# Linear-attention cross-attention block followed by a top-2 mixture of experts

A Trainium2 kernel in raw Bass, and a series of changes to it. Each change is traced through the code, then its result is given.

The kernel handles 16 tiles of 128 rows in passes: keys and values, queries and attention, then output projection, layer norm and gating, and last the expert products. Each engine runs its own program, and semaphore counts alone tie the engines together. In `step3` the work is pipelined: each step `t` serves several tiles, from `t` back to `t - 8`, and most buffers have two slots chosen by parity. The tensor engine writes the logits to `lg_ps`, and the vector engine takes the top values and indices from them and stores them in `choice_v` and `choice_i`. After `step3` the vector engine builds the routing from those two buffers.

## The inputs

The reference program's inputs, by name, type and shape:

~~~text
x: float32 [4, 512, 256]
ctx_1024: float32 [4, 512, 256]
mask_BxS2_ff1: float32 [4, 512]
L0_xattn_wq: float32 [256, 256]
L0_xattn_wk: float32 [256, 256]
L0_xattn_wv: float32 [256, 256]
L0_xattn_ln_gamma: float32 [256]
L0_xattn_ln_beta: float32 [256]
L0_xattn_dense_w: float32 [256, 256]
L0_xattn_dense_b: float32 [256]
L0_ffn_gate_w: float32 [8, 256]
L0_ffn_w1: float32 [8, 1024, 256]
L0_ffn_w2: float32 [8, 256, 1024]
~~~

## The kernel

This version passes the check below. Parts that the changes do not touch are left out, as marked.

~~~python
from contextlib import ExitStack
import concourse.bass as bass
import numpy as np
from concourse import mybir
F32 = mybir.dt.float32
F16 = mybir.dt.float16
I32 = mybir.dt.int32
U32 = mybir.dt.uint32
ALU = mybir.AluOpType
ACT = mybir.ActivationFunctionType
AX = mybir.AxisListType
P = 128
B, S, D = 4, 512, 256
N = B * S
DC = D // P
H, DH = 16, 16
HPC = P // DH
E, F, TOPK = 8, 1024, 2
FC = F // P
NT = N // P
NH = S // H
NLT = P // NH
TPB = S // P
ST = N * TOPK // P + E - 1
UNIT = D * F // P
VA = P + 2
KVW = P + HPC
NORM1, NORM2 = 2.0 ** 11, 2.0 ** 15
GATE_UP = 2.0 ** 12
PAD = N
EPS_IN, EPS_LN, EPS_K = 1e-5, 1e-6, 1e-6
CONSTS = {}
# ... lines 33 to 38 left out
CW = _at
# ... lines 40 to 42 left out
    def put(name, value):
        a, b = CONSTS[name]
        c[:, a:b] = value
# ... lines 46 to 60 left out
def build(nc, xq, xr, ctxT, maskT, wq, wkv, wd, gamma, beta, gbT, bd, gw, w1, w2, consts, out):
    x2_rows = nc.dram_tensor("x2_rows", [N + P, 2 * D], F16).ap()
    with ExitStack() as stack:
        def sb(name, shape, dt=F32):
            return stack.enter_context(nc.sbuf_tensor(name, shape, dt))
        def sem(name):
            return stack.enter_context(nc.semaphore(name))
        bank = [stack.enter_context(nc.psum_tensor(f"bank{i}", [P, 512], F32)) for i in range(8)]
# ... lines 69 to 72 left out
        wd_sb = sb("wd_sb", [P, DC, D])
        gw_sb = sb("gw_sb", [P, DC, E])
        gamma_sb = sb("gamma_sb", [P, D])
        beta_sb = sb("beta_sb", [P, D])
        gbT_sb = sb("gbT_sb", [P, 2, DC])
        vgb_sb = sb("vgb_sb", [P, 2, DC, P])
        vgamma_sb, vbeta_sb = vgb_sb[:, 0], vgb_sb[:, 1]
        w_sq = sb("w_sq", [P, 2 * E])
        w_root = sb("w_root", [P, 2 * E])
        w_scale = sb("w_scale", [P, 2 * E])
        unscale = sb("unscale", [P, E])
        bd_sb = sb("bd_sb", [1, D])
        c_sb = sb("c_sb", [P, CW])
        def const(name):
            a, b = CONSTS[name]
            return c_sb[:, a:b]
        ident = const("ident")
        x_sb = sb("x_sb", [P, NT, D])
        mask_sb = sb("mask_sb", [P, NT])
        masks_sb = sb("masks_sb", [P, NT, 2])
        ctx_sb = x_sb[:, 0:TPB, :].rearrange("p t (c n) -> p t c n", c=DC)
        kv_stat = sb("kv_stat", [P, 2, 2, 6])
        kv_mv = sb("kv_mv", [P, 2, 2, 2])
        kv_std = sb("kv_std", [P, 2, 2])
        kv_sc = sb("kv_sc", [P, 2, 2, 2])
# ... lines 98 to 110 left out
        def place(k):
            return w_sb[:, k + 1:k + 3].rearrange("p a (t d) -> p (a t) d", d=D)
        xq_sb = place(E + 2)
        att_sb = place(E + 4)
        heads_sb = place(E + 6)
        work = sb("work", [P, 9, 2, D])
        xn_sb, xT_sb, qn_sb, qr_sb, qpT_sb, head_sb, aT_sb, on_sb, x2T_sb = (work[:, i] for i in range(9))
        squares = work[:, 0:4].rearrange("p i a d -> p (i a d)")
        x1_sb, x2_sb = wkv_sb[:, 0].rearrange("p (a d) -> p a d", a=2), wkv_sb[:, 1].rearrange("p (a d) -> p a d", a=2)
        x2p_sb = vgb_sb[:, :, :, :].rearrange("p a c n -> p a (c n)").bitcast(F16)
        z_sb = sb("z_sb", [P, 2, H])
        stat = {k: sb(f"stat_{k}", [P, 2, 6]) for k in "qor"}
        mv = {k: sb(f"mv_{k}", [P, 2, 2]) for k in "qor"}
        std = {k: sb(f"std_{k}", [P, 2, 1]) for k in "qor"}
        rs = {k: sb(f"rs_{k}", [P, 2, 1]) for k in "qor"}
        nmr = {k: sb(f"nmr_{k}", [P, 2, 1]) for k in "qor"}
        lg_sb = sb("lg_sb", [P, 2, E])
        top_v = sb("top_v", [P, 2, 8])
        top_i = sb("top_i", [P, 2, 8], U32)
        carved = [0]
        def carve(*shape):
            size = int(np.prod(shape))
            a = carved[0]
            carved[0] += size
            names = "abc"[:len(shape)]
            spread = " ".join(names)
            return work1[:, a:a + size].rearrange(f"p ({spread}) -> p {spread}", **dict(zip(names, shape)))
        onehot = carve(TOPK * NT, E).rearrange("p (k t) e -> p k t e", k=TOPK)
        choice_v, choice_i = carve(TOPK, NT), carve(TOPK, NT)
        picked = carve(TOPK * NT, E)
        chosen = carve(NT, E)
        totT, incl, tiles_cmp, base = (carve(E, NT) for _ in range(4))
# ... lines 143 to 168 left out
        slot_scale = carve(ST)
        def lent(a, n, dt=F16):
            return x_sb[:, a:a + 2 * n].rearrange("p (u n) d -> p u (n d)", u=2).bitcast(dt)
        hT_sb, xg_sb, gT_sb, y_sb = lent(0, 2), lent(8, 1), lent(10, 1), lent(12, 1, F32)
# ... lines 173 to 197 left out
        xq_in, xstat_done, xmv_done, xmvcopy_done, xstd_done, xrs_done = (
            sem(n) for n in ("xq_in", "xstat_done", "xmv_done", "xmvcopy_done", "xstd_done", "xrs_done"))
        spread_in = [sem(f"spread_in{i}") for i in range(B)]
        xn_done, xTps_done, xT_done, q_done, qn_done, relu_q = (
            sem(n) for n in ("xn_done", "xTps_done", "xT_done", "q_done", "qn_done", "relu_q"))
        qTps_done, qpT_done, attps_done, den_done, z_done, att_done = (
            sem(n) for n in ("qTps_done", "qpT_done", "attps_done", "den_done", "z_done", "att_done"))
        head_done = sem("head_done")
        aTps_done, aT_done, o_done, on_done, ogamma_done, og_done = (
            sem(n) for n in ("aTps_done", "aT_done", "o_done", "on_done", "ogamma_done", "og_done"))
        x1_done, x2_done, x2Tps_done, x2T_done, lgps_done = (
            sem(n) for n in ("x1_done", "x2_done", "x2Tps_done", "x2T_done", "lgps_done"))
        x2hi_done, x2lo_done = sem("x2hi_done"), sem("x2lo_done")
        x1_stored, x2_stored = ([sem(f"{n}{i}") for i in range(2)] for n in ("x1_stored", "x2_stored"))
        lg_done, topv_done, topi_done, choicev_done, choicei_done = (
            sem(n) for n in ("lg_done", "topv_done", "topi_done", "choicev_done", "choicei_done"))
        stat_done = {k: sem(f"stat_done_{k}") for k in "qor"}
        mv_done = {k: sem(f"mv_done_{k}") for k in "qor"}
        std_done = {k: sem(f"std_done_{k}") for k in "qor"}
        rs_done = {k: sem(f"rs_done_{k}") for k in "qor"}
        nmr_done = {k: sem(f"nmr_done_{k}") for k in "qor"}
        slot_step, chosen_done, within_done, total_done, gdiff_done, gexp_done = (
            sem(n) for n in ("slot_step", "chosen_done", "within_done", "total_done", "gdiff_done", "gexp_done"))
        spread_done, slots_done, exp_done, slot_done, gate_done = (
            sem(n) for n in ("spread_done", "slots_done", "exp_done", "slot_done", "gate_done"))
        zero_done, zero_stored = sem("zero_done"), sem("zero_stored")
        gathered = [sem(f"gathered{i}") for i in range(2)]
        grow_done, row_done, gTps_done, gT_done, hps_done = (
# ... lines 226 to 230 left out
        SMALL, LATE = 3, 5
        def wait(eng, s, count):
            if not isinstance(count, int) or count > 0:
                eng.wait_ge(s, count)
        def plain(eng, *needs):
            eng.wait_ge(consts_in, 16)
            for s, count in needs:
                wait(eng, s, count)
        def live(t, n):
            return not isinstance(t, int) or 0 <= t < n
        def col(t):
            return bass.DynSlice(t, 1)
        def behind(t, u, k):
            return t - k, (u - k) % TPB
        def batch_of(t, u):
            return t // TPB if isinstance(t, int) else (t - u) // TPB
        def unit(k):
            return w_sb[:, col(k + 1)].rearrange("p a n -> p (a n)")
        def split(k):
            both = w_sb[:, col(k)].rearrange("p a n -> p (a n)").bitcast(F16)
            return both[:, 0:UNIT], both[:, UNIT:2 * UNIT]
        HALF = UNIT // 2
        CONV2, CONV3 = 3, 9
        SQ3 = CONV3 - 2
        SPLIT = 2 * (2 * E - 2)
        def pass1(eng, step):
            for t in range(TPB):
                step(t, t)
            with eng.Fori(1, B) as b:
                for u in range(TPB):
                    step(b * TPB + u, u)
            for t in range(NT, NT + 4):
                step(t, t % TPB)
        def pass23(eng, step, lag):
            first = lag + 2
            for t in range(first):
                step(t, t % 2)
            with eng.Fori(first // 2, NT // 2) as i:
                for u in range(2):
                    step(i * 2 + u, u)
            for t in range(NT, NT + lag):
                step(t, t % 2)
# ... lines 273 to 282 left out
        def _(sp):
# ... lines 284 to 292 left out
            with sp.Fori(1, B) as b:
                for u in range(TPB):
                    t = b * TPB + u
                    sp.wait_ge(kv_done, t - (TPB - 1))
                    sp.dma_start(ctx_sb[:, u], ctxT[:, col(t)].rearrange("p a c n -> p (a c) n")).then_inc(ctx_in[u], 16)
                sp.wait_ge(xq_in, b * 16)
                here = bass.DynSlice(b * TPB, TPB)
                sp.dma_start(xq_sb[:, here], xq[:, here]).then_inc(xq_in, 16)
            for dst, src in ((wq_sb[:, :, :], wq), (gbT_sb[:, :, :], gbT), (wd_sb[:, :, :], wd), (gw_sb[:, :, :], gw),
                             (bd_sb[:, :], bd)):
                sp.dma_start(dst, src).then_inc(late_in, 16)
            sp.wait_ge(zero_done, 1)
            sp.dma_start(x2_rows[N:N + P, :], zero_sb[:, :].bitcast(F16)).then_inc(zero_stored, 16)
            sp.dma_start(out[N:N + P, :], zero_sb[:, :]).then_inc(zero_stored, 16)
            sp.wait_ge(kv_done, NT)
            sp.dma_start(x_sb[:, :, :], xr).then_inc(x_in, 16)
            def spread(b):
                sp.wait_ge(att_done, (b + 1) * TPB)
                for i in range(NLT):
                    sp.dma_start(heads_sb[b * NH:(b + 1) * NH, i::NLT, :],
                                 att_sb[i * NH:(i + 1) * NH, b * TPB:(b + 1) * TPB]).then_inc(spread_in[b], 16)
            for e in (0, 1):
                sp.dma_start(unit(E + e), w2[:, e]).then_inc(w2_in[e], 16)
            for b in range(B):
                if b == B - 1:
                    sp.wait_ge(xTps_done, NT)
                    for e in (2, 3):
                        sp.dma_start(unit(E + e), w2[:, e]).then_inc(w2_in[e], 16)
                spread(b)
            for b in range(B):
                sp.wait_ge(spread_in[b], 16 * NLT)
            for e in (4, 5):
                sp.dma_start(unit(E + e), w2[:, e]).then_inc(w2_in[e], 16)
            def step(t, u):
                s, us = t - 4, u
                if live(s, NT):
                    wait(sp, x1_done, s + 1)
                    sp.dma_start(out[bass.DynSlice(s * P, P), :], x1_sb[:, us]).then_inc(x1_stored[us], 16)
                s, us = t - 7, (u - 7) % 2
                if live(s, NT):
                    wait(sp, x2lo_done, s + 1)
                    sp.dma_start(x2_rows[bass.DynSlice(s * P, P), :], x2p_sb[:, us]).then_inc(x2_stored[us], 16)
                if isinstance(t, int) and t == NT + 1:
                    sp.wait_ge(head_done, NT)
# ... lines 337 to 340 left out
        def _(pe):
            def transpose(dst, src, chunks, done, eye=ident):
                for c in range(chunks):
                    last = nc.tensor.transpose(dst[:, c * P:(c + 1) * P], src[:, c * P:(c + 1) * P], eye)
                last.then_inc(done, 1)
            def add_squares(a, b):
                pe.wait_ge(sq_done, b + 1)
                nc.tensor.matmul(total_sq[a, b][:, 0:b - a], const("ones"), w_sq[:, a:b],
                                 start=True, stop=True).then_inc(sqsum_done, 1)
# ... lines 350 to 370 left out
            pe.wait_ge(consts_in, 16)
            pe.wait_ge(late_in, 16 * LATE)
            def step2(t, u):
                s, us = t - 4, u
                if live(s, NT):
                    wait(pe, qn_done, s + 1)
                    wait(pe, relu_q, s * DC)
                    transpose(qT_ps, qn_sb[:, us], DC, qTps_done)
                s, us = t - 1, (u - 1) % 2
                if live(s, NT):
                    if isinstance(s, int) and s == 1:
                        pe.wait_ge(vn_done, NT)
                    wait(pe, xT_done, s + 1)
                    wait(pe, qn_done, s - 1)
                    for c in range(DC):
                        last = nc.tensor.matmul(q_ps[us][:, 0:D], xT_sb[:, us, c * P:(c + 1) * P], wq_sb[:, c, :],
                                                start=(c == 0), stop=(c == DC - 1))
                    last.then_inc(q_done, 1)
                s, us = t - 5, (u - 5) % 2
                if live(s, NT):
                    b = s // TPB
                    wait(pe, kvbd_done, (b + 1) * DC)
                    wait(pe, kvsum_done, (b + 1) * DC)
                    wait(pe, qpT_done, s + 1)
                    wait(pe, att_done, s)
                    batch = kvbd[:, col(b)].rearrange("p a c n -> p (a c) n")
                    for c in range(DC):
                        last = nc.tensor.matmul(att_ps[:, c * KVW:(c + 1) * KVW], qpT_sb[:, us, c * P:(c + 1) * P],
                                                batch[:, c, :], start=True, stop=True)
                    last.then_inc(attps_done, 1)
                if live(t, NT):
                    wait(pe, xn_done, t + 1)
                    wait(pe, xT_done, t)
                    transpose(xT_ps, xn_sb[:, u], DC, xTps_done)
                if isinstance(t, int) and t == CONV2 - 1:
                    add_squares(0, E)
            pass23(pe, step2, LAG2)
            pe.wait_ge(kvbd_done, DC * B)
            def step3(t, u):
                s, us = t - 6, u
                if live(s, NT):
                    wait(pe, x2_done, s + 1)
                    wait(pe, x2T_done, s)
                    transpose(x2T_ps, x2_sb[:, us], DC, x2Tps_done)
                if live(t, NT):
                    wait(pe, head_done, t + 1)
                    wait(pe, aT_done, t)
                    transpose(aT_ps, head_sb[:, u], DC, aTps_done)
                s, us = t - 7, (u - 7) % 2
                if live(s, NT):
                    wait(pe, x2T_done, s + 1)
                    wait(pe, lg_done, s)
                    for c in range(DC):
                        last = nc.tensor.matmul(lg_ps[:, 0:E], x2T_sb[:, us, c * P:(c + 1) * P], gw_sb[:, c, :],
                                                start=(c == 0), stop=(c == DC - 1))
                    last.then_inc(lgps_done, 1)
                s, us = t - 1, (u - 1) % 2
                if live(s, NT):
                    wait(pe, aT_done, s + 1)
                    wait(pe, on_done, s - 1)
                    for c in range(DC):
                        nc.tensor.matmul(o_ps[us][:, 0:D], aT_sb[:, us, c * P:(c + 1) * P], wd_sb[:, c, :],
                                         start=(c == 0), stop=False)
                    nc.tensor.matmul(o_ps[us][:, 0:D], const("ones")[0:1, :], bd_sb[0:1, :],
                                     start=False, stop=True).then_inc(o_done, 1)
                if isinstance(t, int) and t == CONV3 - 1:
                    add_squares(E, 2 * E - 2)
            pass23(pe, step3, LAG3)
            pe.wait_ge(chosen_done, 1)
            flat = chosen[:, :, :].rearrange("p t e -> p (t e)")
            nc.tensor.matmul(within_ps[:, 0:NT * E], const("tri"), flat, start=True, stop=True).then_inc(within_done, 1)
            nc.tensor.matmul(total_ps[:, 0:NT * E], const("ones"), flat, start=True, stop=True).then_inc(total_done, 1)
            add_squares(2 * E - 2, 2 * E)
            for k in range(TOPK * NT):
                if k % NT == 0:
                    pe.wait_ge(spread_done, k // NT + 1)
                last = nc.tensor.matmul(slots_ps[:, 0:3 * ST], in_row[:, k, :], carry[:, k].rearrange("p a s -> p (a s)"),
                                        start=(k == 0), stop=(k == TOPK * NT - 1))
            last.then_inc(slots_done, 1)
            pe.wait_ge(exp_done, 1)
# ... lines 451 to 453 left out
            def rows_T(j, par):
                wait(pe, gathered[par], (j - par) * 8 + 16)
                wait(pe, gT_done, j)
                transpose(gT_ps, xg_sb[:, par], 2 * DC, gTps_done, ident16[:, :])
            def expert(j, layer):
                e = pe.value_load(exp_i[0:1, col(j)], min_val=0, max_val=E - 1)
                return split(layer * E + e)
# ... lines 461 to 501 left out
        def _(act):
            def norm(dst, src, r, m, done):
                nc.scalar.activation(dst, src, ACT.Identity, bias=m, scale=r).then_inc(done, 1)
            def root(k, s, us, eps):
                wait(act, mv_done[k], s + 1)
                nc.scalar.activation(std[k][:, us], mv[k][:, us, 1:2], ACT.Sqrt, bias=const(eps)).then_inc(std_done[k], 1)
            def sum_squares(k, before, need, count, dst=squares):
                plain(act, (need, count), (sq_done, before))
                nc.scalar.activation(dst, unit(k), ACT.Square, accum_out=w_sq[:, col(k)]).then_inc(sq_done, 1)
            def roots(a, b, parts):
                act.wait_ge(sqsum_done, parts)
                nc.scalar.activation(w_root[:, a:b], total_sq[a, b][:, 0:b - a], ACT.Sqrt).then_inc(root_done, 1)
            def leading(k, half, count, scaled=False):
# ... lines 515 to 518 left out
                else:
                    plain(act, (wlo_done, count - half))
                    nc.scalar.activation(split(k)[0][:, a:b], unit(k)[:, a:b], ACT.Copy,
                                         scale=w_scale[:, col(k)]).then_inc(whi_done, 1)
            act.wait_ge(consts_in, 16)
            def step1(t, u):
                par = u % 2
                if live(t, NT):
# ... lines 527 to 529 left out
                    nc.scalar.activation(kv_std[:, par], kv_mv[:, par, :, 1], ACT.Sqrt,
                                         bias=const("eps_ln")).then_inc(kvstd_done, 1)
                s, us = t - 1, (u - 1) % TPB
                par = us % 2
# ... lines 534 to 550 left out
                if live(t, NT):
                    a, b = u % 2 * HALF, (u % 2 + 1) * HALF
                    act.dma_start(unit(e)[:, a:b], w1[:, col(e)].rearrange("p a n -> p (a n)")[:, a:b]).then_inc(w1_in[odd], 16)
            pass1(act, step1)
            act.wait_ge(late_in, 16 * LATE)
            act.wait_ge(xmvcopy_done, B)
            nc.scalar.activation(x_std[:, :], x_mv[:, :, 1], ACT.Sqrt, bias=const("eps_in")).then_inc(xstd_done, 1)
            def step2(t, u):
                s, us = t - 1, (u - 1) % 2
                if live(s, NT):
                    wait(act, xTps_done, s + 1)
                    nc.scalar.copy(xT_sb[:, us], xT_ps[:, 0:D]).then_inc(xT_done, 1)
                s, us = t - 3, (u - 3) % 2
                if live(s, NT):
                    wait(act, nmr_done["q"], s + 1)
                    norm(qn_sb[:, us], q_ps[us][:, 0:D], rs["q"][:, us], nmr["q"][:, us], qn_done)
                s, us = t - 4, u
                if live(s, NT):
                    wait(act, qTps_done, s + 1)
                    wait(act, qpT_done, s - 1)
                    for c in range(DC):
                        nc.scalar.activation(qr_sb[:, us, c * P:(c + 1) * P], qT_ps[:, c * P:(c + 1) * P], ACT.Relu,
                                             bias=gbT_sb[:, 1, c:c + 1], scale=gbT_sb[:, 0, c:c + 1]).then_inc(relu_q, 1)
                s, us = t - 2, u
                if live(s, NT):
                    root("q", s, us, "eps_ln")
                if isinstance(t, int) and t == CONV2 - 1:
                    sum_squares(E - 1, E, w1_in[1], 16 * E, w_sb[:, 0])
                    roots(0, E, 1)
                if isinstance(t, int) and t == CONV2:
                    act.wait_ge(scale_done, 1)
                i, half = t - CONV2, (u - CONV2) % 2
                if live(i, 2 * E):
                    leading((i - half) // 2, half, i, scaled=half == 1)
# ... lines 585 to 588 left out
            def step3(t, u):
                s, us = t - 1, (u - 1) % 2
                if live(s, NT):
                    wait(act, aTps_done, s + 1)
                    nc.scalar.copy(aT_sb[:, us], aT_ps[:, 0:D]).then_inc(aT_done, 1)
                s, us = t - 3, (u - 3) % 2
                if live(s, NT):
                    wait(act, nmr_done["o"], s + 1)
                    norm(on_sb[:, us], o_ps[us][:, 0:D], rs["o"][:, us], nmr["o"][:, us], on_done)
                s, us = t - 6, u
                if live(s, NT):
                    wait(act, x2_done, s + 1)
                    wait(act, x2_stored[us], (s - us) * 8)
                    nc.scalar.copy(x2p_sb[:, us, 0:D], x2_sb[:, us]).then_inc(x2hi_done, 1)
                    wait(act, x2Tps_done, s + 1)
                    wait(act, lgps_done, s - 1)
                    nc.scalar.copy(x2T_sb[:, us], x2T_ps[:, 0:D]).then_inc(x2T_done, 1)
                s, us = t - 2, u
                if live(s, NT):
                    root("o", s, us, "eps_ln")
                s, us = t - 4, u
                if live(s, NT):
                    root("r", s, us, "eps_in")
                if isinstance(t, int) and SQ3 <= t < CONV3:
                    e = 4 + t - SQ3
                    sum_squares(E + e, E + e + 1, w2_in[e], 16)
                if isinstance(t, int) and t == CONV3 - 1:
                    roots(E, 2 * E - 2, 2)
                    act.wait_ge(scale_done, 2)
                i, half = t - CONV3, (u - CONV3) % 2
                if live(i, 2 * E - 4):
                    leading(E + (i - half) // 2, half, 2 * E + i)
# ... lines 621 to 648 left out
            def gated(j, par):
                wait(act, yps_done, j + 1)
                wait(act, added, (j - 1) * 16)
                nc.scalar.mul(y_sb[:, par], y_ps[par][:, 0:D], slot_gate[:, col(j)]).then_inc(y_done, 1)
            pass4(act, step4)
            gated(ST - 1, (ST - 1) % 2)
        @block.gpsimd
        def _(pool):
            nc.gpsimd.memset(zero_sb[:, :], 0.0).then_inc(zero_done, 1)
            pool.wait_ge(small_in, 16 * SMALL)
            def step1(t, u):
                s, us = t - 1, (u - 1) % 2
                if live(s, NT):
                    wait(pool, kn_done, s + 1)
                    wait(pool, kp_done, s - 1)
                    nc.gpsimd.tensor_tensor(k_g[:, us], k_n[:, us], gamma_sb[:, :], ALU.mult).then_inc(kvgamma_done, 1)
                    wait(pool, kvgamma_done, s + 1)
                    nc.gpsimd.tensor_tensor(k_g[:, us], k_g[:, us], beta_sb[:, :], ALU.add).then_inc(kvbeta_done, 1)
            pass1(pool, step1)
            pool.wait_ge(x_in, 16)
            def step2(t, u):
                if live(t, NT):
                    row = x_sb[:, col(t)].rearrange("p a d -> p (a d)")
                    nc.gpsimd.tensor_tensor(row, row, beta_sb[:, :], ALU.add).then_inc(xb_done, 1)
                i, half = t - CONV2 + 1, (u - CONV2 + 1) % 2
                if isinstance(i, int) and i == 0:
                    pool.wait_ge(scale_done, 1)
                if half == 0 and live(i, 2 * E):
                    raw = unit(i // 2)[:, HALF:]
                    nc.gpsimd.tensor_tensor(raw, raw, w_scale[:, col(i // 2)].to_broadcast([P, HALF]), ALU.mult).then_inc(scaled_done, 1)
                i, half = t - CONV2 - 1, (u - CONV2 - 1) % 2
                if half == 1 and live(i, 2 * E):
                    k = (i - half) // 2
                    plain(pool, (whi_done, i + 1))
                    hi, lo = split(k)
                    nc.gpsimd.tensor_tensor(lo[:, HALF:], unit(k)[:, HALF:], hi[:, HALF:], ALU.subtract).then_inc(wlo_done, 1)
            pass23(pool, step2, LAG2)
            for b in range(B):
                pool.wait_ge(spread_in[b], 16 * NLT)
            def step3(t, u):
                if live(t, NT):
                    wait(pool, aTps_done, t - 1)
                    nc.gpsimd.tensor_copy(head_sb[:, u].rearrange("p (n e) -> p n e", e=DH),
                                          heads_sb[:, :, bass.DynSlice(t * DH, DH)]).then_inc(head_done, 1)
                s, us = t - 3, (u - 3) % 2
                if live(s, NT):
                    wait(pool, on_done, s + 1)
                    nc.gpsimd.tensor_tensor(on_sb[:, us], on_sb[:, us], gamma_sb[:, :], ALU.mult).then_inc(og_done, 1)
                s, us = t - 6, u
                if live(s, NT):
                    wait(pool, x2hi_done, s + 1)
                    nc.gpsimd.tensor_tensor(x2p_sb[:, us, D:], x2_sb[:, us], x2p_sb[:, us, 0:D], ALU.subtract).then_inc(x2lo_done, 1)
            pass23(pool, step3, LAG3)
            for i, k in enumerate((2 * E - 2, 2 * E - 1)):
                pool.wait_ge(whi_done, SPLIT + i + 1)
                hi, lo = split(k)
                nc.gpsimd.tensor_tensor(lo, unit(k), hi, ALU.subtract).then_inc(wlo_done, 1)
            pool.wait_ge(slot_done, 1)
            for par in range(2):
                pool.wait_ge(x2_stored[par], 16 * NT // 2)
                pool.wait_ge(x1_stored[par], 16 * NT // 2)
            pool.wait_ge(zero_stored, 32)
            def gather(j, par, copied, before):
                nc.gpsimd.tensor_copy(grow_sb[:, par], slot_row[:, col(j)]).then_inc(copied, 1)
                plain(pool, (copied, before))
                nc.gpsimd.indirect_dma_start(
                    out=xg_sb[:, par], out_offset=None, in_=x2_rows,
                    in_offset=bass.IndirectOffsetOnAxis(ap=grow_sb[:, par], axis=0)).then_inc(gathered[par], 16)
            def step4(j, par):
                if live(j + 3, ST):
                    wait(pool, gathered[1 - par], (j + 1) * 8 + 8 + 8 * par)
                    wait(pool, gTps_done, j + 2)
                    gather(j + 3, 1 - par, grow_done, j + 1)
                wait(pool, added, j * 16)
                nc.gpsimd.tensor_copy(row_sb[:, par], slot_row[:, col(j)]).then_inc(row_done, 1)
                plain(pool, (row_done, j + 1), (y_done, j + 1))
                nc.gpsimd.indirect_dma_start(
# ... lines 726 to 728 left out
            gather(1, 1, grow_first, 2)
            pool.wait_ge(gTps_done, 1)
            pool.wait_ge(gathered[0], 16)
            gather(2, 0, grow_first, 3)
            pass4(pool, step4)
            pool.wait_ge(added, ST * 16)
        @block.vector
        def _(dve):
            def stats(k, s, us, src):
                nc.vector.bn_stats(stat[k][:, us], src).then_inc(stat_done[k], 1)
                plain(dve, (stat_done[k], s + 1))
                nc.vector.bn_aggr(mv[k][:, us], stat[k][:, us]).then_inc(mv_done[k], 1)
            def inverse(k, s, us, used):
                wait(dve, std_done[k], s + 1)
                if used is not None:
                    wait(dve, used, s - 1)
                nc.vector.reciprocal(rs[k][:, us], std[k][:, us]).then_inc(rs_done[k], 1)
            def shift(k, s, us):
                wait(dve, rs_done[k], s + 1)
                nc.vector.scalar_tensor_tensor(nmr[k][:, us], mv[k][:, us, 0:1], -1.0, rs[k][:, us],
                                               ALU.mult, ALU.mult).then_inc(nmr_done[k], 1)
            def scales(a, b, parts, norm):
                bits = w_root[:, a:b].bitcast(I32)
                dve.wait_ge(root_done, parts)
                nc.vector.tensor_scalar(bits, bits, 0x7F800000, None, ALU.bitwise_and).then_inc(pow_done, 1)
                dve.wait_ge(pow_done, parts)
                nc.vector.tensor_scalar(w_root[:, a:b], w_root[:, a:b], 2.0 ** -60, None, ALU.max).then_inc(clamp_done, 1)
                dve.wait_ge(clamp_done, parts)
                nc.vector.reciprocal(w_scale[:, a:b], w_root[:, a:b]).then_inc(inv_done, 1)
                dve.wait_ge(inv_done, parts)
                nc.vector.tensor_scalar(w_scale[:, a:b], w_scale[:, a:b], norm / 2, None, ALU.mult).then_inc(scale_done, 1)
            def rest(k, a, b, count):
                wait(dve, whi_done, count + 1)
                hi, lo = split(k)
                nc.vector.scalar_tensor_tensor(lo[:, a:b], unit(k)[:, a:b], w_scale[:, col(k)], hi[:, a:b],
                                               ALU.mult, ALU.subtract).then_inc(wlo_done, 1)
            dve.wait_ge(consts_in, 16)
            nc.vector.tensor_copy(ident16[:, :], ident).then_inc(ident16_done, 1)
# ... lines 767 to 770 left out
            for c in range(DC):
                for dst, src in ((vgamma_sb, gamma_sb), (vbeta_sb, beta_sb)):
                    nc.vector.tensor_tensor(dst[:, c], src[:, c * P:(c + 1) * P], const("blocks"), ALU.mult).then_inc(vgb_done, 1)
            dve.wait_ge(mask2_done, 2)
            def step1(t, u):
# ... lines 776 to 795 left out
                if live(s, NT):
                    wait(dve, kvbeta_done, s + 1)
                    wait(dve, acc_done, s - 1)
                    nc.vector.tensor_scalar(kp_sb[:, us], k_g[:, us], 0.0, EPS_K, ALU.max, ALU.add).then_inc(kp_done, 1)
                if live(r, NT):
                    wait(dve, kvnmr_done, r + 1)
# ... lines 802 to 804 left out
                if live(q, NT):
                    if uq == 0:
                        wait(dve, xq_in, 16 * (q // TPB) + 16)
                    if uq == 0:
                        wait(dve, xmvcopy_done, q // TPB)
                    nc.vector.bn_stats(x_stat[:, uq % 2], xq_sb[:, col(q)].rearrange("p a d -> p (a d)")).then_inc(xstat_done, 1)
                if live(s, NT):
                    nc.vector.tensor_copy(va_sb[:, us, :, P:VA], masks_sb[:, col(s)].to_broadcast([P, DC, 2])).then_inc(vmask_done, 1)
                if live(q, NT):
                    plain(dve, (xstat_done, q + 1))
# ... lines 815 to 837 left out
            def step2(t, u):
                r, ur = t - 3, (u - 3) % 2
                if live(r, NT):
                    inverse("q", r, ur, qn_done)
                s, us = t - 5, (u - 5) % 2
                if live(s, NT):
                    wait(dve, relu_q, (s + 1) * DC)
                    nc.vector.tensor_scalar(qpT_sb[:, us], qr_sb[:, us], EPS_K, None, ALU.add).then_inc(qpT_done, 1)
                s, us = t - 6, u
                if live(s, NT):
                    wait(dve, attps_done, s + 1)
                    both = att_ps[:, 0:DC * KVW].rearrange("p (c n) -> p c n", c=DC)
                    z = z_sb[:, us].rearrange("p (c h) -> p c h", c=DC)
                    nc.vector.tensor_scalar(z, both[:, :, P:KVW], EPS_K, None, ALU.add).then_inc(den_done, 1)
                if live(r, NT):
                    shift("q", r, ur)
                if live(s, NT):
                    wait(dve, den_done, s + 1)
                    nc.vector.reciprocal(z_sb[:, us], z_sb[:, us]).then_inc(z_done, 1)
                if live(t, NT):
                    wait(dve, xTps_done, t - 1)
                    nc.vector.tensor_scalar(xn_sb[:, u], xq_sb[:, col(t)].rearrange("p a d -> p (a d)"), x_mv[:, col(t), 0],
                                            x_rs[:, col(t)], ALU.subtract, ALU.mult).then_inc(xn_done, 1)
                if live(s, NT):
                    wait(dve, z_done, s + 1)
                    rows = att_sb[:, col(s)].rearrange("p a d -> p (a d)")
                    for c in range(DC):
                        last = nc.vector.tensor_tensor(
                            rows[:, c * P:(c + 1) * P].rearrange("p (h e) -> p h e", h=HPC),
                            both[:, c, 0:P].rearrange("p (h e) -> p h e", h=HPC),
                            z[:, c, :].unsqueeze(2).to_broadcast([P, HPC, DH]), ALU.mult)
                    last.then_inc(att_done, 1)
                s, us = t - 2, u
                if live(s, NT):
                    wait(dve, q_done, s + 1)
                    stats("q", s, us, q_ps[us][:, 0:D])
                if isinstance(t, int) and t == CONV2:
                    scales(0, E, 1, NORM1)
                i, half = t - CONV2 - 1, (u - CONV2 - 1) % 2
                if half == 0 and live(i, 2 * E):
                    rest((i - half) // 2, 0, HALF, i)
            pass23(dve, step2, LAG2)
            dve.wait_ge(xb_done, NT)
            def step3(t, u):
                r, ur = t - 3, (u - 3) % 2
                s, us = t - 5, (u - 5) % 2
                if live(r, NT):
                    inverse("o", r, ur, None)
                if live(s, NT):
                    inverse("r", s, us, None)
                if live(r, NT):
                    shift("o", r, ur)
                if live(s, NT):
                    shift("r", s, us)
                    wait(dve, x2lo_done, s - 1)
                    wait(dve, x2Tps_done, s - 1)
                    nc.vector.tensor_scalar(x2_sb[:, us], x1_sb[:, us], mv["r"][:, us, 0:1], rs["r"][:, us],
                                            ALU.subtract, ALU.mult).then_inc(x2_done, 1)
                s, us = t - 8, u
                if live(s, NT):
                    wait(dve, lgps_done, s + 1)
                    nc.vector.tensor_copy(lg_sb[:, us], lg_ps[:, 0:E]).then_inc(lg_done, 1)
                s, us = t - 4, u
                if live(s, NT):
                    wait(dve, og_done, s + 1)
                    wait(dve, x1_stored[us], (s - us) * 8)
                    nc.vector.tensor_tensor(x1_sb[:, us], on_sb[:, us], x_sb[:, col(s)].rearrange("p a d -> p (a d)"),
                                            ALU.add).then_inc(x1_done, 1)
                s, us = t - 2, u
                if live(s, NT):
                    wait(dve, o_done, s + 1)
                    stats("o", s, us, o_ps[us][:, 0:D])
                s, us = t - 8, u
                if live(s, NT):
                    plain(dve, (lg_done, s + 1))
                    nc.vector.max(top_v[:, us], lg_sb[:, us]).then_inc(topv_done, 1)
                s, us = t - 4, u
                if live(s, NT):
                    wait(dve, x1_done, s + 1)
                    stats("r", s, us, x1_sb[:, us])
                s, us = t - 8, u
                if live(s, NT):
                    plain(dve, (topv_done, s + 1))
                    nc.vector.max_index(top_i[:, us], top_v[:, us], lg_sb[:, us]).then_inc(topi_done, 1)
                    nc.vector.tensor_copy(choice_v[:, :, col(s)].rearrange("p k a -> p (k a)"), top_v[:, us, 0:TOPK]).then_inc(choicev_done, 1)
                    wait(dve, topi_done, s + 1)
                    nc.vector.tensor_copy(choice_i[:, :, col(s)].rearrange("p k a -> p (k a)"), top_i[:, us, 0:TOPK]).then_inc(choicei_done, 1)
                if isinstance(t, int) and t == CONV3 - 1:
                    scales(E, 2 * E - 2, 2, NORM2)
                i, half = t - CONV3 - 1, (u - CONV3 - 1) % 2
                if live(i, 2 * E - 4):
                    rest(E + (i - half) // 2, half * HALF, (half + 1) * HALF, 2 * E + i)
            pass23(dve, step3, LAG3)
            steps = [0]
            def chain(ins):
                steps[0] += 1
                ins.then_inc(slot_step, 1)
                dve.wait_ge(slot_step, steps[0])
            tt, ts = nc.vector.tensor_tensor, nc.vector.tensor_scalar
            dve.wait_ge(choicev_done, NT)
            dve.wait_ge(choicei_done, NT)
            experts = const("iota_e").unsqueeze(1)
            for k in range(TOPK):
                chain(tt(onehot[:, k], choice_i[:, k].unsqueeze(2).to_broadcast([P, NT, E]),
                         experts.to_broadcast([P, NT, E]), ALU.is_equal))
            tt(chosen[:, :, :], onehot[:, 0], onehot[:, 1], ALU.add).then_inc(chosen_done, 1)
            tt(gdiff[:, 0], choice_v[:, 1], choice_v[:, 0], ALU.subtract).then_inc(gdiff_done, 1)
            dve.wait_ge(total_done, 1)
            chain(nc.vector.tensor_copy(totT[:, :, :], total_ps[:, 0:NT * E].rearrange("p (t e) -> p e t", e=E)))
            chain(nc.vector.tensor_tensor_scan(incl[:, :, :].rearrange("p e t -> p (e t)"), const("restart"),
                                               totT[:, :, :].rearrange("p e t -> p (e t)"), 0.0, ALU.mult, ALU.add))
            chain(tt(tiles_cmp[:, :, :], incl[:, :, NT - 1:NT].to_broadcast([P, E, NT]),
                     const("fill").unsqueeze(1).to_broadcast([P, E, NT]), ALU.is_gt))
            chain(nc.vector.tensor_reduce(tiles_of[:, :], tiles_cmp[:, :, :], AX.X, ALU.add))
            chain(nc.vector.tensor_tensor_scan(ends[:, :], const("ones")[:, 0:E], tiles_of[:, :], 0.0, ALU.mult, ALU.add))
            chain(tt(starts[:, :], ends[:, :], tiles_of[:, :], ALU.subtract))
            chain(tt(base[:, :, :], incl[:, :, :], totT[:, :, :], ALU.subtract))
            chain(nc.vector.scalar_tensor_tensor(base[:, :, :], starts[:, :].unsqueeze(2).to_broadcast([P, E, NT]), float(P),
                                                 base[:, :, :], ALU.mult, ALU.add))
# ... lines 957 to 1009 left out
            def step4(j, par):
                for half in range(2):
                    a, b = half * 512, (half + 1) * 512
                    wait(dve, hhi_done, j * 2 + half + 1)
                    nc.vector.tensor_tensor(hT_sb[:, 1, a:b], hT_ps[half][:, :], hT_sb[:, 0, a:b], ALU.subtract).then_inc(hlo_done, 1)
                if live(j + 2, ST):
                    rows_out(j + 2, par)
# ... lines 1017 to 1019 left out
def kernel(x, ctx_1024, mask_BxS2_ff1, L0_xattn_wq, L0_xattn_wk, L0_xattn_wv, L0_xattn_ln_gamma, L0_xattn_ln_beta,
# ... lines 1021 to 1023 left out
    def chunked(w):
        return np.asarray(w).reshape(DC, P, -1).transpose(1, 0, 2)
# ... lines 1026 to 1045 left out
    args = [nc.dram_tensor(name, a.shape, F32, kind="ExternalInput").ap() for name, a in arrays.items()]
    out = nc.dram_tensor("out", [N + P, D], F32, kind="ExternalOutput").ap()
# ... lines 1048 to 1052 left out
~~~

## The check

Each version is built for the chip and then run in the instruction-level simulator with its race detector on. The run must end, and the outputs must be finite and agree with the reference within bounds. A version can fail by a data race (a PSUM bank conflict among them), a semaphore race, a deadlock, NaN or inf, wrong values, a read of memory that it has not written, or a refusal by the build. The simulator fills memory that was never written with NaN and refuses most reads of bytes that still belong to an earlier tile.

## Change 1, to the kernel above

~~~diff
--- before.py
+++ after.py
@@ -209,8 +209,8 @@
             sem(n) for n in ("x1_done", "x2_done", "x2Tps_done", "x2T_done", "lgps_done"))
         x2hi_done, x2lo_done = sem("x2hi_done"), sem("x2lo_done")
         x1_stored, x2_stored = ([sem(f"{n}{i}") for i in range(2)] for n in ("x1_stored", "x2_stored"))
-        lg_done, topv_done, topi_done, choicev_done, choicei_done = (
-            sem(n) for n in ("lg_done", "topv_done", "topi_done", "choicev_done", "choicei_done"))
+        topv_done, topi_done, choicev_done, choicei_done = (
+            sem(n) for n in ("topv_done", "topi_done", "choicev_done", "choicei_done"))
         stat_done = {k: sem(f"stat_done_{k}") for k in "qor"}
         mv_done = {k: sem(f"mv_done_{k}") for k in "qor"}
         std_done = {k: sem(f"std_done_{k}") for k in "qor"}
@@ -419,7 +419,7 @@
                 s, us = t - 7, (u - 7) % 2
                 if live(s, NT):
                     wait(pe, x2T_done, s + 1)
-                    wait(pe, lg_done, s)
+                    wait(pe, topi_done, s)
                     for c in range(DC):
                         last = nc.tensor.matmul(lg_ps[:, 0:E], x2T_sb[:, us, c * P:(c + 1) * P], gw_sb[:, c, :],
                                                 start=(c == 0), stop=(c == DC - 1))
@@ -879,6 +879,12 @@
             pass23(dve, step2, LAG2)
             dve.wait_ge(xb_done, NT)
             def step3(t, u):
+                s, us = t - 8, u
+                if live(s, NT):
+                    wait(dve, lgps_done, s + 1)
+                    if us == 0:
+                        wait(dve, choicev_done, s // 2)
+                        wait(dve, choicei_done, s // 2)
                 r, ur = t - 3, (u - 3) % 2
                 s, us = t - 5, (u - 5) % 2
                 if live(r, NT):
@@ -888,15 +894,15 @@
                 if live(r, NT):
                     shift("o", r, ur)
                 if live(s, NT):
-                    shift("r", s, us)
+                    wait(dve, rs_done["r"], s + 1)
                     wait(dve, x2lo_done, s - 1)
                     wait(dve, x2Tps_done, s - 1)
                     nc.vector.tensor_scalar(x2_sb[:, us], x1_sb[:, us], mv["r"][:, us, 0:1], rs["r"][:, us],
                                             ALU.subtract, ALU.mult).then_inc(x2_done, 1)
                 s, us = t - 8, u
                 if live(s, NT):
-                    wait(dve, lgps_done, s + 1)
-                    nc.vector.tensor_copy(lg_sb[:, us], lg_ps[:, 0:E]).then_inc(lg_done, 1)
+                    plain(dve)
+                    nc.vector.max(top_v[:, us], lg_ps[:, 0:E]).then_inc(topv_done, 1)
                 s, us = t - 4, u
                 if live(s, NT):
                     wait(dve, og_done, s + 1)
@@ -909,19 +915,18 @@
                     stats("o", s, us, o_ps[us][:, 0:D])
                 s, us = t - 8, u
                 if live(s, NT):
-                    plain(dve, (lg_done, s + 1))
-                    nc.vector.max(top_v[:, us], lg_sb[:, us]).then_inc(topv_done, 1)
+                    plain(dve, (topv_done, s + 1))
+                    nc.vector.max_index(top_i[:, us], top_v[:, us], lg_ps[:, 0:E]).then_inc(topi_done, 1)
                 s, us = t - 4, u
                 if live(s, NT):
                     wait(dve, x1_done, s + 1)
                     stats("r", s, us, x1_sb[:, us])
                 s, us = t - 8, u
-                if live(s, NT):
-                    plain(dve, (topv_done, s + 1))
-                    nc.vector.max_index(top_i[:, us], top_v[:, us], lg_sb[:, us]).then_inc(topi_done, 1)
-                    nc.vector.tensor_copy(choice_v[:, :, col(s)].rearrange("p k a -> p (k a)"), top_v[:, us, 0:TOPK]).then_inc(choicev_done, 1)
+                if live(s, NT) and us == 1:
+                    pair = bass.DynSlice(s - 1, 2)
+                    nc.vector.tensor_copy(choice_v[:, :, pair], top_v[:, :, 0:TOPK].rearrange("p t k -> p k t")).then_inc(choicev_done, 1)
                     wait(dve, topi_done, s + 1)
-                    nc.vector.tensor_copy(choice_i[:, :, col(s)].rearrange("p k a -> p (k a)"), top_i[:, us, 0:TOPK]).then_inc(choicei_done, 1)
+                    nc.vector.tensor_copy(choice_i[:, :, pair], top_i[:, :, 0:TOPK].rearrange("p t k -> p k t")).then_inc(choicei_done, 1)
                 if isinstance(t, int) and t == CONV3 - 1:
                     scales(E, 2 * E - 2, 2, NORM2)
                 i, half = t - CONV3 - 1, (u - CONV3 - 1) % 2
@@ -934,8 +939,8 @@
                 ins.then_inc(slot_step, 1)
                 dve.wait_ge(slot_step, steps[0])
             tt, ts = nc.vector.tensor_tensor, nc.vector.tensor_scalar
-            dve.wait_ge(choicev_done, NT)
-            dve.wait_ge(choicei_done, NT)
+            dve.wait_ge(choicev_done, NT // 2)
+            dve.wait_ge(choicei_done, NT // 2)
             experts = const("iota_e").unsqueeze(1)
             for k in range(TOPK):
                 chain(tt(onehot[:, k], choice_i[:, k].unsqueeze(2).to_broadcast([P, NT, E]),
~~~

The change lets `max` and `max_index` read the logits straight from `lg_ps`, copies `top_v` and `top_i` out once per pair of tiles, and replaces `shift("r")` with a wait on `rs_done["r"]`. Two things are to be checked: whether `lg_ps` keeps each tile's logits until `max_index` has read them, and whether `top_v` and `top_i` hold both tiles of a pair when the paired copies read them.

The tensor engine writes tile `s` into `lg_ps` behind `wait(pe, topi_done, s)`, and that count is reached when `max_index` of tile `s - 1` completes. `max_index` itself waits for `topv_done` at `s + 1`, so `max` has finished too. Both reads of a tile precede the next write. No circle arises: the vector engine's step `t` needs `lgps_done` of tile `t - 8` and `o_done` of tile `t - 2`, both from the tensor engine's step `t - 1`, which itself waits for nothing later than the vector engine's step `t - 1`.

With `s = t - 8`, `us` is the parity of `s`. The copies run at odd `s`, after `topv_done` and `topi_done` reach `s + 1`, so both slots are filled. The next writer, tile `s + 1`, has `us == 0` and first waits for `(s + 1) // 2` copies of each kind. Odd `s` gives 8 copies, matching `NT // 2`.

The `x2_sb` instruction reads `mv["r"]` and `rs["r"]`, not `nmr["r"]`. The Trainium skill, "VectorE: DVE Perf Modes", says a per-partition scalar that the preceding DVE op wrote is read stale with no semaphore between the two; `wait(dve, rs_done["r"], s + 1)` puts such a wait between the reciprocal into `rs["r"]` and the `x2_sb` instruction.

Verdict: it passes the check.

Result: the version passed the check.

## Change 2, on top of change 1

~~~diff
--- before.py
+++ after.py
@@ -4,6 +4,7 @@
 from concourse import mybir
 F32 = mybir.dt.float32
 F16 = mybir.dt.float16
+BF16 = mybir.dt.bfloat16
 I32 = mybir.dt.int32
 U32 = mybir.dt.uint32
 ALU = mybir.AluOpType
@@ -82,6 +83,9 @@
         w_scale = sb("w_scale", [P, 2 * E])
         unscale = sb("unscale", [P, E])
         bd_sb = sb("bd_sb", [1, D])
+        bd_parts = sb("bd_parts", [1, 3, D], BF16)
+        bias_rows = sb("bias_rows", [3, D], BF16)
+        ones16 = sb("ones16", [3, P], BF16)
         c_sb = sb("c_sb", [P, CW])
         def const(name):
             a, b = CONSTS[name]
@@ -124,7 +128,6 @@
         std = {k: sb(f"std_{k}", [P, 2, 1]) for k in "qor"}
         rs = {k: sb(f"rs_{k}", [P, 2, 1]) for k in "qor"}
         nmr = {k: sb(f"nmr_{k}", [P, 2, 1]) for k in "qor"}
-        lg_sb = sb("lg_sb", [P, 2, E])
         top_v = sb("top_v", [P, 2, 8])
         top_i = sb("top_i", [P, 2, 8], U32)
         carved = [0]
@@ -207,6 +210,7 @@
             sem(n) for n in ("aTps_done", "aT_done", "o_done", "on_done", "ogamma_done", "og_done"))
         x1_done, x2_done, x2Tps_done, x2T_done, lgps_done = (
             sem(n) for n in ("x1_done", "x2_done", "x2Tps_done", "x2T_done", "lgps_done"))
+        bias_step, bias_in, ones16_done = sem("bias_step"), sem("bias_in"), sem("ones16_done")
         x2hi_done, x2lo_done = sem("x2hi_done"), sem("x2lo_done")
         x1_stored, x2_stored = ([sem(f"{n}{i}") for i in range(2)] for n in ("x1_stored", "x2_stored"))
         topv_done, topi_done, choicev_done, choicei_done = (
@@ -313,6 +317,9 @@
                                  att_sb[i * NH:(i + 1) * NH, b * TPB:(b + 1) * TPB]).then_inc(spread_in[b], 16)
             for e in (0, 1):
                 sp.dma_start(unit(E + e), w2[:, e]).then_inc(w2_in[e], 16)
+            sp.wait_ge(bias_step, 5)
+            for i in range(3):
+                sp.dma_start(bias_rows[i:i + 1, :], bd_parts[:, i]).then_inc(bias_in, 16)
             for b in range(B):
                 if b == B - 1:
                     sp.wait_ge(xTps_done, NT)
@@ -431,7 +438,7 @@
                     for c in range(DC):
                         nc.tensor.matmul(o_ps[us][:, 0:D], aT_sb[:, us, c * P:(c + 1) * P], wd_sb[:, c, :],
                                          start=(c == 0), stop=False)
-                    nc.tensor.matmul(o_ps[us][:, 0:D], const("ones")[0:1, :], bd_sb[0:1, :],
+                    nc.tensor.matmul(o_ps[us][:, 0:D], ones16[:, :], bias_rows[:, :],
                                      start=False, stop=True).then_inc(o_done, 1)
                 if isinstance(t, int) and t == CONV3 - 1:
                     add_squares(E, 2 * E - 2)
@@ -665,6 +672,14 @@
                     wait(pool, kvgamma_done, s + 1)
                     nc.gpsimd.tensor_tensor(k_g[:, us], k_g[:, us], beta_sb[:, :], ALU.add).then_inc(kvbeta_done, 1)
             pass1(pool, step1)
+            nc.gpsimd.memset(ones16[:, :], 1.0).then_inc(ones16_done, 1)
+            pool.wait_ge(late_in, 16 * LATE)
+            for i in range(3):
+                pool.wait_ge(bias_step, 2 * i)
+                nc.gpsimd.tensor_copy(bd_parts[:, i], bd_sb[:, :]).then_inc(bias_step, 1)
+                if i < 2:
+                    pool.wait_ge(bias_step, 2 * i + 1)
+                    nc.gpsimd.tensor_tensor(bd_sb[:, :], bd_sb[:, :], bd_parts[:, i], ALU.subtract).then_inc(bias_step, 1)
             pool.wait_ge(x_in, 16)
             def step2(t, u):
                 if live(t, NT):
~~~

The change splits `bd_sb` into three BF16 parts, moves them by DMA into `bias_rows`, adds the bias by a matmul with `ones16`, and drops `lg_sb`. Two things are to be checked: whether the `bias_step` counts order the copies and subtractions so that the parts sum to the bias, and whether `bias_rows` and `ones16` are completely written before the matmul in `step3` reads them.

The pool engine copies at `bias_step` 0, 2 and 4 and subtracts at 1 and 3; each instruction adds one. Every copy therefore sees the finished remainder, and the total is 5. Three BF16 parts of 8 significant bits cover an FP32 mantissa, and three rows of ones sum them. After `pass1` the pool waits here only for its own `bias_step` counts and for `late_in` at 80, from five transfers that SP issues before its wait for 5.

No engine waits on `bias_in`. The three transfers precede the `spread` transfers on SP's queue, and those span `NH` = 32 partitions on both sides, hence 16 engines. The Trainium skill, "DMA: Bandwidth & Descriptors", says a semaphore increment lands only after every earlier write of that engine. So `spread_in` at `16 * NLT` covers `bias_rows`; the pool waits for it, then `head_done`, `aTps_done` and `aT_done` lead to the matmul.

`ones16` lies on partitions 0 to 2, all core 0's. Core 0 reaches the `bd_parts` copies, whose counts the pool awaits, only after its share of the memset. No printed instruction names `lg_sb`.

Verdict: it passes the check.

Result: the version passed the check.

## Change 3, on top of change 1

This one passes the check and is taken as given; a later change starts from it.

~~~diff
--- before.py
+++ after.py
@@ -124,7 +124,6 @@
         std = {k: sb(f"std_{k}", [P, 2, 1]) for k in "qor"}
         rs = {k: sb(f"rs_{k}", [P, 2, 1]) for k in "qor"}
         nmr = {k: sb(f"nmr_{k}", [P, 2, 1]) for k in "qor"}
-        lg_sb = sb("lg_sb", [P, 2, E])
         top_v = sb("top_v", [P, 2, 8])
         top_i = sb("top_i", [P, 2, 8], U32)
         carved = [0]
@@ -209,8 +208,8 @@
             sem(n) for n in ("x1_done", "x2_done", "x2Tps_done", "x2T_done", "lgps_done"))
         x2hi_done, x2lo_done = sem("x2hi_done"), sem("x2lo_done")
         x1_stored, x2_stored = ([sem(f"{n}{i}") for i in range(2)] for n in ("x1_stored", "x2_stored"))
-        topv_done, topi_done, choicev_done, choicei_done = (
-            sem(n) for n in ("topv_done", "topi_done", "choicev_done", "choicei_done"))
+        lg_done, topv_done, topi_done, choicev_done, choicei_done = (
+            sem(n) for n in ("lg_done", "topv_done", "topi_done", "choicev_done", "choicei_done"))
         stat_done = {k: sem(f"stat_done_{k}") for k in "qor"}
         mv_done = {k: sem(f"mv_done_{k}") for k in "qor"}
         std_done = {k: sem(f"std_done_{k}") for k in "qor"}
~~~

## Change 4, on top of change 1

~~~diff
--- before.py
+++ after.py
@@ -124,7 +124,6 @@
         std = {k: sb(f"std_{k}", [P, 2, 1]) for k in "qor"}
         rs = {k: sb(f"rs_{k}", [P, 2, 1]) for k in "qor"}
         nmr = {k: sb(f"nmr_{k}", [P, 2, 1]) for k in "qor"}
-        lg_sb = sb("lg_sb", [P, 2, E])
         top_v = sb("top_v", [P, 2, 8])
         top_i = sb("top_i", [P, 2, 8], U32)
         carved = [0]
@@ -893,8 +892,6 @@
                     inverse("r", s, us, None)
                 if live(r, NT):
                     shift("o", r, ur)
-                if live(s, NT):
-                    wait(dve, rs_done["r"], s + 1)
                     wait(dve, x2lo_done, s - 1)
                     wait(dve, x2Tps_done, s - 1)
                     nc.vector.tensor_scalar(x2_sb[:, us], x1_sb[:, us], mv["r"][:, us, 0:1], rs["r"][:, us],
~~~

The change deletes `lg_sb` and removes the `live(s, NT)` line and the `rs_done["r"]` wait, so the `x2_sb` instruction and its two waits follow `shift("o", r, ur)` under `live(r, NT)`. Two things are to be checked: whether the `x2_sb` instruction runs exactly once for each tile `s` from 0 to `NT - 1`, and whether `rs["r"]` is complete when that instruction reads it.

In `step3`, `r` is `t - 3` and `s` is `t - 5`. The `x2_sb` instruction now stands under `live(r, NT)`, true for `t` from 3 to 18. Over those steps `s` goes from -2 to 13. The instruction runs 16 times, but twice for tiles that do not exist and never for tiles 14 and 15.

The first of these runs is `step3(3, 1)`. There `us` is `(1 - 5) % 2` = 0, and both waits have the count -3, for which `wait` issues nothing. The instruction reads `mv["r"][:, us, 0:1]`. That buffer is written by `bn_aggr` inside `stats("r", s, us, x1_sb[:, us])`, under `s` = `t - 4`, so first at `t` = 4. At `t` = 3 the vector engine reads `mv["r"]` before anything has been written to it.

`rs["r"]` has a second fault: `inverse("r", s, us, None)` first runs at `t` = 5, and no wait on `rs_done["r"]` now separates it from its reader. That pair meets two steps later, so the unwritten `mv["r"]` comes first.

Verdict: it reads memory that it has not written, or goes out of bounds.

Result: the version read memory that it had not written, or went out of bounds.

~~~text
RuntimeError: Attempt to read data for sbuf tensor mv_r (id: 46) accessed memory that's uninitialized
~~~

## Change 5, on top of change 3

~~~diff
--- before.py
+++ after.py
@@ -124,6 +124,7 @@
         std = {k: sb(f"std_{k}", [P, 2, 1]) for k in "qor"}
         rs = {k: sb(f"rs_{k}", [P, 2, 1]) for k in "qor"}
         nmr = {k: sb(f"nmr_{k}", [P, 2, 1]) for k in "qor"}
+        lg_sb = sb("lg_sb", [P, 2, E])
         top_v = sb("top_v", [P, 2, 8])
         top_i = sb("top_i", [P, 2, 8], U32)
         carved = [0]
@@ -878,12 +879,6 @@
             pass23(dve, step2, LAG2)
             dve.wait_ge(xb_done, NT)
             def step3(t, u):
-                s, us = t - 8, u
-                if live(s, NT):
-                    wait(dve, lgps_done, s + 1)
-                    if us == 0:
-                        wait(dve, choicev_done, s // 2)
-                        wait(dve, choicei_done, s // 2)
                 r, ur = t - 3, (u - 3) % 2
                 s, us = t - 5, (u - 5) % 2
                 if live(r, NT):
@@ -892,15 +887,13 @@
                     inverse("r", s, us, None)
                 if live(r, NT):
                     shift("o", r, ur)
-                if live(s, NT):
-                    wait(dve, rs_done["r"], s + 1)
                     wait(dve, x2lo_done, s - 1)
                     wait(dve, x2Tps_done, s - 1)
                     nc.vector.tensor_scalar(x2_sb[:, us], x1_sb[:, us], mv["r"][:, us, 0:1], rs["r"][:, us],
                                             ALU.subtract, ALU.mult).then_inc(x2_done, 1)
                 s, us = t - 8, u
                 if live(s, NT):
-                    plain(dve)
+                    plain(dve, (lgps_done, s + 1))
                     nc.vector.max(top_v[:, us], lg_ps[:, 0:E]).then_inc(topv_done, 1)
                 s, us = t - 4, u
                 if live(s, NT):
~~~

The change restores `lg_sb`, moves the `lgps_done` wait to `max`, drops the `choicev_done` and `choicei_done` waits in `step3`, and puts the `x2_sb` instruction under `live(r, NT)` without the `rs_done["r"]` wait. Two things are to be checked: whether `top_v` and `top_i` are overwritten only after the paired copies read them, and whether the `x2_sb` instruction runs once per live `s`, after `rs["r"]` is complete.

The paired copies run at odd `s`, first at `t` = 9, and the next write to `top_v[:, 0]` is the `max` at `t` = 10. With the `choicev_done` and `choicei_done` waits gone, the `rs_done["o"]` wait in `shift("o", r, ur)` at `t` = 10, whose count comes from a reciprocal issued behind the copies, keeps the copies ahead of it. This first reuse of a slot lies at `t` = 10, behind the steps that the second place concerns.

The `x2_sb` instruction now follows `shift("o", r, ur)` under `live(r, NT)`, with `r` = `t - 3`. It runs for `t` from 3 to 18, where `s` = `t - 5` goes from -2 to 13. Tiles 14 and 15 get no run, and two runs belong to no tile.

At `t` = 3 the two waits have the count -3 and are not issued. The instruction reads `mv["r"]` in slot 0, whose writer, `bn_aggr` in `stats("r", ...)`, first runs at `t` = 4 under `s` = `t - 4`. The read meets memory never written. The missing `rs_done["r"]` wait is a second fault, but `inverse("r", ...)` first runs at `t` = 5, so `mv["r"]` is met first.

Verdict: it reads memory that it has not written, or goes out of bounds.

Result: the version read memory that it had not written, or went out of bounds.

~~~text
RuntimeError: Attempt to read data for sbuf tensor mv_r (id: 46) accessed memory that's uninitialized
~~~

## Change 6, on top of change 1

~~~diff
--- before.py
+++ after.py
@@ -124,7 +124,6 @@
         std = {k: sb(f"std_{k}", [P, 2, 1]) for k in "qor"}
         rs = {k: sb(f"rs_{k}", [P, 2, 1]) for k in "qor"}
         nmr = {k: sb(f"nmr_{k}", [P, 2, 1]) for k in "qor"}
-        lg_sb = sb("lg_sb", [P, 2, E])
         top_v = sb("top_v", [P, 2, 8])
         top_i = sb("top_i", [P, 2, 8], U32)
         carved = [0]
@@ -939,8 +938,8 @@
                 ins.then_inc(slot_step, 1)
                 dve.wait_ge(slot_step, steps[0])
             tt, ts = nc.vector.tensor_tensor, nc.vector.tensor_scalar
-            dve.wait_ge(choicev_done, NT // 2)
-            dve.wait_ge(choicei_done, NT // 2)
+            dve.wait_ge(choicev_done, NT)
+            dve.wait_ge(choicei_done, NT)
             experts = const("iota_e").unsqueeze(1)
             for k in range(TOPK):
                 chain(tt(onehot[:, k], choice_i[:, k].unsqueeze(2).to_broadcast([P, NT, E]),
~~~

The change deletes `lg_sb` and raises the counts that the vector engine waits for on `choicev_done` and `choicei_done` after `step3` from `NT // 2` to `NT`. Two things are to be checked: whether every remaining instruction does without `lg_sb`, and whether the copies into `choice_v` and `choice_i` increment `choicev_done` and `choicei_done` as far as `NT`.

In the version it starts from, `max` and `max_index` both take `lg_ps[:, 0:E]` as their input, and the copy that filled `lg_sb` is gone from `step3`. No printed instruction names the buffer, so its deletion takes nothing from any reader.

`choicev_done` and `choicei_done` are each incremented by one copy, and both copies stand under `if live(s, NT) and us == 1:`. `us` is the parity of `s`, so over the 16 tiles the condition holds for `s` = 1, 3, up to 15. Each semaphore receives 8 increments in all. The vector engine's `dve.wait_ge(choicev_done, NT)` asks for 16.

Every instruction that adds to `choicev_done` stands on this same queue, ahead of the wait, and has already been counted. The vector engine stops at 8 of 16. The addition into `chosen`, which increments `chosen_done`, sits behind that wait and is never issued. The tensor engine therefore stops at `pe.wait_ge(chosen_done, 1)`, before the matmuls of `within_ps` and `total_ps`. Neither engine can move, and the run cannot end.

Verdict: it deadlocks.

Result: the version deadlocked.

~~~text
DeadlockException: Deadlock detected!
simulate(): machine quiescent with 43 timeline(s) still parked — deadlock:
  core 0 I-3213: parked on SemWait { wait: SyncWait { sync_type: semaphore, id: 217, ant_name: Some("gdiff_done"), wait_mode: sem_ge_imm, wait_value: Some(1), wait_reg: None }, receive_overhead_ns: 8 }
  core 0 I-3216: parked on DeviceAcquire { device: Engine { engine: Activation, component: WAIT_STAGE }, role: OTHER, parts: DeviceParts { mask: 65535, mode: 0 } }
  core 0 I-3659: parked on SemWait { wait: SyncWait { sync_type: semaphore, id: 127, ant_name: Some("whi_done"), wait_mode: sem_ge_imm, wait_value: Some(29), wait_reg: None }, receive_overhead_ns: 35 }
  core 0 I-3661: parked on DeviceAcquire { device: Engine { engine: Pool, component: WAIT_STAGE }, role: OTHER, parts: DeviceParts { mask: 65535, mode: 0 } }
[cut]
~~~

## Change 7, on top of change 1

~~~diff
--- before.py
+++ after.py
@@ -124,7 +124,6 @@
         std = {k: sb(f"std_{k}", [P, 2, 1]) for k in "qor"}
         rs = {k: sb(f"rs_{k}", [P, 2, 1]) for k in "qor"}
         nmr = {k: sb(f"nmr_{k}", [P, 2, 1]) for k in "qor"}
-        lg_sb = sb("lg_sb", [P, 2, E])
         top_v = sb("top_v", [P, 2, 8])
         top_i = sb("top_i", [P, 2, 8], U32)
         carved = [0]
@@ -894,7 +893,7 @@
                 if live(r, NT):
                     shift("o", r, ur)
                 if live(s, NT):
-                    wait(dve, rs_done["r"], s + 1)
+                    shift("r", s, us)
                     wait(dve, x2lo_done, s - 1)
                     wait(dve, x2Tps_done, s - 1)
                     nc.vector.tensor_scalar(x2_sb[:, us], x1_sb[:, us], mv["r"][:, us, 0:1], rs["r"][:, us],
~~~

The change deletes `lg_sb` and puts a call of `shift("r", s, us)` in place of the `rs_done["r"]` wait ahead of the `x2_sb` instruction. Two things are to be checked: whether `rs["r"]` is complete before `shift` and the `x2_sb` instruction read it, and whether the added write of `nmr["r"]` and increment of `nmr_done["r"]` conflict with no other access or wait.

`inverse("r", s, us, None)` waits for `std_done["r"]` at `s + 1` and issues the reciprocal into `rs["r"]`, which adds one to `rs_done["r"]`. `shift("r", s, us)` begins with `wait(dve, rs_done[k], s + 1)`, the same semaphore and count as the removed line. Its own instruction and the `x2_sb` instruction behind it therefore both read a finished `rs["r"]`. `mv["r"]` is finished as well, since `root("r", s, us, "eps_in")` waits for `mv_done` before it produces `std_done`.

The added instruction writes `nmr["r"][:, us]`, a tensor of its own under the key `r`. The activation engine's `norm` calls in `step2` and `step3` take `nmr["q"]` and `nmr["o"]`, and the `x2_sb` instruction takes `x1_sb`, `mv["r"]` and `rs["r"]`. Slot `us` is rewritten two tiles later by the same vector engine, behind the `rs_done["r"]` wait in `shift`, whose count comes from a reciprocal issued after the earlier write. `nmr_done["r"]` rises by one per tile, and no printed line waits on it, so no count is upset.

`lg_sb` has no reader left: `max` and `max_index` take `lg_ps`. Its deletion removes only storage.

Verdict: it passes the check.

Result: the version passed the check.
